# A change to a kernel

A Trainium2 kernel in Tile. Each change is traced through the code before it is run; then its result is given, and at the end why.

## The inputs

The reference program's inputs, by name, type and shape:

~~~text
L0_attn_x: float32 [8, 1024, 512]
L0_attn_W1: float32 [512, 3072]
L0_attn_b1: float32 [3072]
L0_attn_W2: float32 [1024, 512]
L0_attn_b2: float32 [512]
L0_attn_init_h: float32 [1024]
L0_ffn_gate_w: float32 [512, 32]
L0_ffn_shared_gate_w: float32 [512, 1024]
L0_ffn_shared_up_w: float32 [512, 1024]
L0_ffn_shared_down_w: float32 [1024, 512]
L0_ffn_routed_gate_w: float32 [32, 512, 1024]
L0_ffn_routed_up_w: float32 [32, 512, 1024]
L0_ffn_routed_down_w: float32 [32, 1024, 512]
~~~

## The kernel

This version passes the check below. Parts that the changes do not touch are left out, as marked.

~~~python
from contextlib import ExitStack
import concourse.bass as bass
import concourse.tile as tile
from concourse import mybir
from concourse.masks import make_identity
from concourse._compat import with_exitstack
FP = mybir.dt.float32
I32 = mybir.dt.int32
AF = mybir.ActivationFunctionType
ALU = mybir.AluOpType
AX = mybir.AxisListType
ET = mybir.EngineType
DRAM = bass.MemoryType.DRAM
PSUM = bass.MemoryType.PSUM
P = 128
T = 512
NT = T // P
BL = 32
NA = P // BL
C = 384
CT = C // P
WIDTHS = (
# ... lines 23 to 25 left out
EPS = 1e-5
# ... lines 27 to 44 left out
):
    nc = tc.nc
    B, S, H = x.shape
    N = B * S
    DI = init_h.shape[0]
    E, _, I = rgate_w.shape
    KH = H // P
    NJ = DI // P
    NI = I // P
    NTILE = N // P
    NCHUNK = N // T
    CPS = S // T
    assert len(WIDTHS) == E and max(WIDTHS) <= C and list(WIDTHS) == sorted(WIDTHS, reverse=True)
    KOV = -(-(N - WIDTHS[-1]) // C)
    least = [sum(w + 1 for w in WIDTHS[E - m :]) for m in range(1, E + 1)]
    MAXOV = max(m + 1 + (N - n) // C for m, n in enumerate(least) if n <= N)
    NCOL = (E + MAXOV) * CT
    HA = H // NA
    xf = x.rearrange("b s h -> (b s) h")
    of = out.rearrange("b s h -> (b s) h")
    const = ctx.enter_context(tc.tile_pool(name="const", bufs=1))
    dram = ctx.enter_context(tc.tile_pool(name="dram", bufs=1, space=DRAM))
    xnd = dram.tile([N, H], FP, name="xnd")
    rec1 = dram.tile([N + 1, H], FP, name="rec1")
    rec2 = dram.tile([N + 1, 3 * H], FP, name="rec2")
    def work(name):
        return pools["work"].tile([P, 512], FP, tag="w", name=name)
    pools = {}
    ident = const.tile([P, P], FP, name="ident")
    make_identity(nc, ident)
    ones = const.tile([P, P], FP, name="ones")
    nc.vector.memset(ones, 1.0)
    upper = const.tile([P, P], FP, name="upper")
# ... lines 78 to 82 left out
    def iota(name, n, step, base, cm=0):
        tf = const.tile([P, n], FP, name=name)
        def fill():
            ti = const.tile([P, n], I32, name=name + "_i", tag="iota_i")
            nc.gpsimd.iota(ti, pattern=[[step, n]], base=base, channel_multiplier=cm)
            nc.vector.tensor_copy(tf, ti)
        later.append(fill)
        return tf
    NIO = max(NCOL, P)
# ... lines 92 to 95 left out
    wid = const.tile([P, E], FP, name="wid")
    def widths(first, last):
        for e in range(first, last):
            nc.vector.memset(wid[:, e : e + 1], float(WIDTHS[e]))
    tok = iota("tok", NTILE, P, 0, cm=1)
    mhalf = const.tile([P, NT], FP, name="mhalf")
    nc.vector.memset(mhalf, -0.5)
    gw = const.tile([P, KH, E], FP, name="gw")
    b2b = const.tile([P, H], FP, name="b2b")
    piece = const.tile([P, 1], FP, name="piece")
    carry = const.tile([P, NJ], FP, name="carry")
    rank = const.tile([P, NTILE], FP, name="rank")
    emax = const.tile([P, NTILE], FP, name="emax")
    ovexp = const.tile([P, MAXOV], I32, name="ovexp")
    nov = const.tile([P, 1], I32, name="nov")
    eid = const.tile([P, E], I32, name="eid")
    def expert(where):
        e = nc.values_load(
            where, engines=[ET.SP], min_val=0, max_val=E - 1,
            skip_runtime_bounds_check_because="the numbers of experts, or a count of them, clamped",
        )
        return [w[bass.ds(e, 1)].rearrange("o a b -> (o a) b") for w in (rgate_w, rup_w, rdown_w)]
    class Chunk:
        def __init__(self, alloc, alloc_w, name, cols, fours, width, w_src, whole=False, direct=True):
            self.whole = whole
            self.direct = direct
            self.alloc, self.alloc_w, self.name, self.w_src = alloc, alloc_w, name, w_src
            self.width, self.cols, self.fours = width, cols, fours
            self.wt, self.src = [], None
            self.tiles = [
                (t, min(P, width - t * P)) for t in range(-(-width // P))
            ]
        def weight(self, tag):
            q = "gud".index(tag)
            w = self.alloc_w([P, KH * I], f"{self.name}_w{tag}")
            w = w.rearrange("p (k f) -> p k f", k=(KH, KH, NI)[q])
            self.src = self.src or self.w_src()
            rows = "(k p) f -> p k f" if tag == "d" else "(p k) f -> p k f"
            nc.sync.dma_start(out=w, in_=self.src[q].rearrange(rows, p=P))
            self.wt.append(w)
        def weights(self):
            for tag in "gud":
                self.weight(tag)
# ... lines 139 to 156 left out
        def gather_rest(self):
            self.rest = []
            for t, n in self.tiles:
                r = self.alloc([P, 3 * H], "rest", f"{self.name}_rest{t}")
                nc.gpsimd.indirect_dma_start(
                    out=r[:n, :], out_offset=None, in_=rec2[:, :],
                    in_offset=bass.IndirectOffsetOnAxis(ap=self.cols(t)[:n, :], axis=0),
                )
                self.rest.append(r)
# ... lines 166 to 191 left out
            def down(j, h):
                for m in range(KH):
                    nc.tensor.matmul(
                        accs[m][:, :W], lhsT=wd[:, j, m * P : (m + 1) * P], rhs=h[:, :W],
                        start=(j == 0), stop=(j == NI - 1),
                    )
# ... lines 198 to 233 left out
        def store(self):
            nb = -(-self.width // BL)
            self.y = ydram[next(yturn) % len(ydram)]
            rows = self.y.rearrange("(b c) (a d) -> a c b d", c=BL, a=NA)
            for a in range(NA):
                nc.sync.dma_start(
                    out=rows[a, :, :nb, :],
                    in_=self.yT[a * BL : (a + 1) * BL, :nb].rearrange("p b m r -> p b (m r)"),
                )
        def fetch(self):
            rows, self.y = self.y, []
            for t, n in self.tiles:
                y = self.alloc([P, H], "y", f"{self.name}_y{t}")
                nc.sync.dma_start(out=y[:n, :], in_=rows[t * P : t * P + n, :])
                self.y.append(y)
        def sums(self, t):
            if t >= len(self.tiles):
                return
            n = self.tiles[t][1]
            name, alloc, r = self.name, self.alloc, self.rest[t]
            z = r[:n, 2 * H :]
            if self.direct:
# ... lines 256 to 260 left out
                nc.vector.tensor_tensor(z, y[:n, :], z, ALU.add)
            else:
                zv = z.rearrange("p (m a r) -> p m a r", a=NA, r=BL)
                y = self.y[t][:n, :].rearrange("p (a m r) -> p m a r", a=NA, r=BL)
                nc.vector.tensor_tensor(zv, y, zv, ALU.add)
            sg = alloc([P, H], "s", f"{name}_s{t}")
            nc.scalar.activation(sg[:n, :], z, AF.Sigmoid)
            self.gate = getattr(self, "gate", {})
            self.gate[t] = z, sg
        def bias(self, t):
            if t < len(self.tiles):
                n, r = self.tiles[t][1], self.rest[t]
                nc.vector.tensor_tensor(r[:n, H : 2 * H], r[:n, H : 2 * H], b2b[:n, :], ALU.add)
        def finish(self, t):
            if t >= len(self.tiles):
                return
            n, col, r = self.tiles[t][1], self.cols(t), self.rest[t]
            z, sg = self.gate[t]
            nc.vector.tensor_tensor(z, z, sg[:n, :], ALU.mult)
            nc.vector.tensor_tensor(z, z, r[:n, H : 2 * H], ALU.mult)
            nc.vector.tensor_tensor(z, z, r[:n, :H], ALU.add)
            nc.gpsimd.indirect_dma_start(
                out=of[:, :], out_offset=bass.IndirectOffsetOnAxis(ap=col[:n, :], axis=0),
                in_=z, in_offset=None, bounds_check=N - 1, oob_is_err=False,
            )
    accs = []
    ydram = [dram.tile([C, H], FP, name=f"ydram{q}") for q in range(3)]
    yturn = iter(range(E))
    NW = 7
    turn = iter(range(3 * E))
    def alloc_w(shape, name):
        i = next(turn) % NW
        return pools["wa" if i < 4 else "wb"].tile(shape, FP, tag=f"w{i}", name=name)
    def alloc2(shape, tag, name):
        bufs = {"xs": 2 * CT, "xsT": 2, "sig": 2, "h": 3, "y": 3, "s": 2, "yT": 2, "rest": CT + 2}
        pool = pools["in" if tag in ("xs", "xsT") else "by"]
        return pool.tile(shape, FP, tag=tag, name=name, bufs=bufs[tag])
    chunks = [
        Chunk(
            alloc2, alloc_w, f"e{e}",
            lambda t, e=e: pools["idx"][:, e * CT + t : e * CT + t + 1],
            lambda t, b, e=e: pools["fours"][:, b, e * CT + t : e * CT + t + 1],
            WIDTHS[e], lambda e=e: expert(eid[0:1, e : e + 1]), e == 0, e == E - 1,
        )
        for e in range(E)
    ]
    NP = DI // (2 * P)
    JOBS = [
# ... lines 309 to 312 left out
    JC = len(JOBS)
    SC = 7 * JC
    NJOB = NCHUNK * JC
    HT = T // 2
    KQ = KH // 2
# ... lines 318 to 320 left out
    sdram = [dram.tile([P, 4 * KQ * P], FP, name=f"sdram{q}") for q in range(JC)]
    c1 = ExitStack()
    hp = c1.enter_context(tc.tile_pool(name="hp", bufs=1))
    xp = c1.enter_context(tc.tile_pool(name="xp", bufs=5))
    op = c1.enter_context(tc.tile_pool(name="op", bufs=1))
    sm = c1.enter_context(tc.tile_pool(name="sm", bufs=2))
    one = c1.enter_context(tc.tile_pool(name="one", bufs=1))
    ps_u = c1.enter_context(tc.tile_pool(name="ps_u", bufs=1, space=PSUM))
    pools["work"] = c1.enter_context(tc.tile_pool(name="ps_p", bufs=1, space=PSUM))
    order = ExitStack()
    order.enter_context(tc.manual_schedule())
    cj = ExitStack()
    jp = cj.enter_context(tc.tile_pool(name="jp", bufs=2, side="right"))
    ps_b = cj.enter_context(tc.tile_pool(name="ps_b", bufs=3, space=PSUM, side="right"))
    ps_x = cj.enter_context(tc.tile_pool(name="ps_x", bufs=1, space=PSUM, side="right"))
    now = 0
    steps = {}
    def at(slot, what, *args):
        assert slot >= now
        steps.setdefault(slot, []).append(lambda: what(*args))
    xnTs = {}
    class Prep:
        def __init__(self, c):
            self.c = c
            self.xs = {}
        def load(self, t):
            i = self.c * NT + t
            x_t = xp.tile([P, H], FP, tag="x", name=f"x{i}")
            nc.sync.dma_start(out=x_t, in_=xf[i * P : (i + 1) * P, :])
            self.xs[t] = x_t
        def stats(self, t):
            i = self.c * NT + t
            if t == 0:
                self.mv = sm.tile([P, NT, 2], FP, tag="mv", name=f"mv{self.c}")
                self.rs = sm.tile([P, NT], FP, tag="rs", name=f"rs{self.c}")
            st = sm.tile([P, 6], FP, tag="st", name=f"st{i}")
            nc.vector.bn_stats(st, self.xs[t])
            nc.vector.bn_aggr(self.mv[:, t, :], st)
        def variance(self, t, n):
            nc.vector.tensor_scalar(
                self.rs[:, t : t + n], self.mv[:, t : t + n, 1], EPS, None, ALU.add
            )
        def spread(self, t, n):
            rs = self.rs[:, t : t + n]
            nc.gpsimd.tensor_tensor(rs, rs, mhalf[:, :n], ALU.pow)
        def keep(self):
            rows = slice(self.c * T, (self.c + 1) * T)
            nc.sync.dma_start(out=rec2[rows, :H], in_=xf[rows, :])
        def normal(self, t):
            nc.vector.tensor_scalar(
                self.xs[t], self.xs[t], self.mv[:, t, 0:1], self.rs[:, t : t + 1],
                ALU.subtract, ALU.mult,
            )
        def store(self, t):
            i = (self.c * NT + t) * P
            nc.sync.dma_start(out=xnd[i : i + P, :], in_=self.xs[t])
        def pieces(self, t):
            i = (self.c * NT + t) * P
            x = self.xs[t] = xp.tile([P, NA, H // NA], FP, tag="x", name=f"xq{self.c * NT + t}")
            rows = xnd[i : i + P, :].rearrange("(b c) (a d) -> a c b d", c=BL, a=NA)
            for a in range(NA):
                nc.sync.dma_start(out=x[a * BL : (a + 1) * BL, :, :], in_=rows[a])
        def turn(self, t):
            if t == 0:
                xnTs[self.c] = jp.tile([P, KH, T], FP, tag="xnT", name=f"xnT{self.c}")
            nc.vector.transpose(
                xnTs[self.c][:, :, t * P : (t + 1) * P].rearrange("p k (b c) -> p b k c", c=BL),
                self.xs[t].rearrange("p b (r k) -> p b k r", k=KH),
            )
        def again(self, t):
            i = (self.c * NT + t) * P
            self.xs[t] = xp.tile([P, H], FP, tag="x", name=f"xr{self.c * NT + t}")
            nc.sync.dma_start(out=self.xs[t], in_=xnd[i : i + P, :])
        def transpose(self, t):
            if t == 0:
                xnTs[self.c] = jp.tile([P, KH, T], FP, tag="xnT", name=f"xnT{self.c}")
            if t > 1:
                tp = work(f"tp{self.c * NT + t}")
            else:
                tp = ps_x.tile([P, 512], FP, tag=f"x{t}", name=f"tp{t}")
# ... lines 401 to 408 left out
        def router(self):
            lgp = work(f"lgp{self.c}")
            for k in range(KH):
                nc.tensor.matmul(
                    lgp[k * E : (k + 1) * E, :], lhsT=gw[:, k, :], rhs=xnTs[self.c][:, k, :],
                    start=True, stop=True, tile_position=(0, k * E),
                )
            self.lgT = xp.tile([P, T], FP, tag="x", name=f"lgT{self.c}")
            nc.scalar.copy(self.lgT, lgp)
        def logits(self):
            self.ps = work(f"lgt{self.c}")
            for t in range(NT):
                nc.tensor.transpose(
                    self.ps[:, t * P : (t + 1) * P], self.lgT[:, t * P : (t + 1) * P], ident
                )
        def choose(self):
# ... lines 425 to 429 left out
            self.top = top = sm.tile([P, NT], FP, tag="top", name=f"top{c}")
            nc.vector.tensor_reduce(top, lg, AX.X, ALU.max)
            oh = sm.tile([P, NT, E], FP, tag="oh", name=f"oh{c}")
# ... lines 433 to 435 left out
            nc.vector.tensor_tensor(
                oh, oh, desc.unsqueeze(1).to_broadcast([P, NT, E]), ALU.mult
            )
            nc.vector.tensor_reduce(emax[:, c * NT : (c + 1) * NT], oh, AX.X, ALU.max)
        def score(self):
            self.sc = sm.tile([P, NT], FP, tag="sc", name=f"sc{self.c}")
            nc.scalar.activation(self.sc, self.top, AF.Sigmoid)
        def scale(self, t):
            i = self.c * NT + t
            xn = self.xs.pop(t)
            nc.vector.tensor_scalar(xn, xn, self.sc[:, t : t + 1], None, ALU.mult)
            at(now + 2, lambda: nc.sync.dma_start(out=rec1[i * P : (i + 1) * P, :], in_=xn))
        def plan(self, g):
            g += 50 if self.c == 1 else 0
            for t in range(NT):
                at(g + 2 + 2 * t, self.load, t)
                at(g + 16 + 2 * t, self.stats, t)
                at(g + 32 + 2 * t, self.normal, t)
                at(g + 35 + 2 * t, self.store, t)
                at(g + 43 + 2 * t, self.pieces, t)
                at(g + 50 + 2 * t, self.turn, t)
                at(g + 72 + 2 * t, self.again, t)
                at(g + 86 + t, self.scale, t)
            at(g + 12, self.keep)
            at(g + 24, self.variance, 0, NT)
            at(g + 28, self.spread, 0, NT)
            at(g + 66, self.router)
            at(g + 72, self.logits)
            at(g + 76, self.choose)
            at(g + 80, self.score)
# ... lines 466 to 468 left out
    vrow = const.tile([4 * NJ, P], FP, name="vrow")
# ... lines 470 to 472 left out
    def load(n):
        p, kind = JOBS[n % JC]
        src, base = cols[kind]
        base += p * 2 * P
        w = natural[n] = jp.tile([P, KH, 2 * P], FP, tag="nat", name=f"nat{n}", bufs=4)
        nc.sync.dma_start(
            out=w, in_=src[:, base : base + 2 * P].rearrange("(p k) f -> p k f", p=P)
        )
# ... lines 481 to 483 left out
    def zero_rows():
        for a in range(NA):
            nc.vector.memset(piece[a * BL : (a + 1) * BL, :], float(a))
        nc.sync.dma_start(out=b2b, in_=b2.unsqueeze(0).to_broadcast([P, H]))
        zrow = op.tile([1, H], FP, tag="ea", name="zrow")
        nc.vector.memset(zrow, 0.0)
        nc.gpsimd.dma_start(out=rec1[N : N + 1, :], in_=zrow)
        for q in range(3):
            nc.gpsimd.dma_start(out=rec2[N : N + 1, q * H : (q + 1) * H], in_=zrow)
    at(30, zero_rows)
    at(4, later[0])
# ... lines 495 to 498 left out
    def blocks(n):
        w = natural[n]
        return [w[:, k : k + KQ, m : m + P] for m in (0, P) for k in (0, KQ)]
    sums = {}
    def sum_tile(n):
        sums[n] = jp.tile([P, 4, KQ, P], FP, tag="sums", name=f"sums{n}", bufs=3)
    def combine(n, q):
# ... lines 506 to 509 left out
        if q == 0:
            nc.gpsimd.tensor_tensor(s[:, 0], A21, A22, ALU.add)
        elif q == 1:
            nc.vector.tensor_tensor(s[:, 1], s[:, 0], A11, ALU.subtract)
        elif q == 3:
            nc.gpsimd.tensor_tensor(s[:, 3], A12, s[:, 1], ALU.subtract)
        else:
            nc.vector.tensor_tensor(s[:, 2], A11, A21, ALU.subtract)
    def save(n):
        nc.sync.dma_start(
            out=sdram[n % JC][:, :], in_=sums[n].rearrange("p s k f -> p (s k f)")
        )
    def fetch(n):
        sum_tile(n)
        nc.sync.dma_start(
            out=sums[n].rearrange("p s k f -> p (s k f)"), in_=sdram[n % JC][:, :]
        )
    for n in range(NJOB):
        if n >= 3:
            at(7 * (n - 2) + 2, load, n)
        if n >= JC:
            at(7 * (n - 2) + 4, fetch, n)
        else:
            for q, s in ((0, 0), (1, 2), (2, 3), (3, 4)):
                at(7 * n + s, combine, n, q)
            at(7 * n + 10, save, n)
    tsum = {}
    def t_sum(c, q):
        b = xnTs[c]
        B11, B12, B21, B22 = (
            b[:, k : k + KQ, m : m + HT] for k in (0, KQ) for m in (0, HT)
        )
        o = jp.tile([P, KQ, HT], FP, tag=f"t{q}", name=f"t{q}_{c}", bufs=1)
        l, r = {
            1: lambda: (B12, B11), 2: lambda: (B22, tsum[c, 1]),
            3: lambda: (B22, B12), 4: lambda: (B21, tsum[c, 2]),
        }[q]()
        nc.vector.tensor_tensor(o, l, r, ALU.subtract)
        tsum[c, q] = o
    for c in range(1, NCHUNK):
        for q, s in ((1, -5), (2, -2), (3, 3), (4, 8)):
            at(SC * c + s, t_sum, c, q)
    outs, banks = {}, {}
    def out_of(n):
        c, q = divmod(n, JC)
        p, kind = JOBS[q]
        outs[n] = jp.tile([P, 2, T], FP, tag="out", name=f"{kind}{c}_{p}", bufs=7)
        return outs[n]
    def bias(n, block):
        p, kind = JOBS[n % JC]
        col = "hfi".index(kind) * NJ + 2 * p + block
        return vec[:, col : col + 1]
    def plain(n, s):
        kind = JOBS[n % JC][1]
        for m in (s, s + 1) if s == 6 else (s,):
            block, k = divmod(m, KH)
            if k == 0:
                banks[n, block] = ps_b.tile([P, 512], FP, tag="b", name=f"b{block}_{n}")
# ... lines 568 to 572 left out
            if k == KH - 1:
                o = outs[n] if block else out_of(n)
                if kind in "gu":
                    nc.scalar.copy(o[:, block, :], ps)
                else:
                    nc.scalar.activation(o[:, block, :], ps, AF.Identity, bias=bias(n, block))
    def multiply(name, n):
        c = n // JC
        kind = JOBS[n % JC][1]
        A11, A12, A21, A22 = blocks(n)
        S = sums.get(n)
        b = xnTs[c]
        def B(k, m):
            return b[:, k * KQ : (k + 1) * KQ, m * HT : (m + 1) * HT]
# ... lines 587 to 596 left out
        if new:
            if bank == "b":
                ps = ps_b.tile([P, 512], FP, tag="b", name=f"b{n}")
            else:
                ps = ps_x.tile([P, 512], FP, tag=f"x{(n + (bank == 'a')) % 2}", name=f"{bank}{n}")
# ... lines 602 to 609 left out
        def part(tag, bufs):
            o = jp.tile([P, HT], FP, tag=tag, name=f"{tag}{n}", bufs=bufs)
            outs[n, tag] = o
            return o
        def evict(o, block):
            if block is None or kind in "gu":
                nc.scalar.copy(o, ps)
            else:
                nc.scalar.activation(o, ps, AF.Identity, bias=bias(n, block))
        if name == "P1":
            out_of(n)
# ... lines 621 to 623 left out
        def join(eng, out, *tags):
            l, r = (outs.pop((n, tag)) for tag in tags)
            at(now + 1, lambda: eng.tensor_tensor(out, l, r, ALU.add))
# ... lines 627 to 634 left out
            evict(part("c", 2), None)
            join(nc.vector, o[:, 0, HT:], "c", "u2")
        elif name == "P7":
            evict(part("u3", 2), 1)
            join(nc.vector if c == NCHUNK - 1 else nc.gpsimd, o[:, 1, HT:], "u3", "p5")
        elif name == "P4":
            evict(o[:, 1, :HT], 1)
            natural.pop(n)
    ORDER = (("P1", 0), ("P4", 2), ("P5", 0), ("P7", 1), ("P2", 0), ("P6", 0), ("P3", 0))
    rnn_h, ffn_h = {}, {}
    class Cell:
        def __init__(self, c, p):
            self.c, self.p = c, p
        def tmp(self, tag):
            return jp.tile([P, 2, T], FP, tag=tag, name=f"{tag}{self.c}_{self.p}", bufs=1)
        def low(self):
            n = JC * self.c + JOBS.index((self.p, "f"))
            self.f, self.i, self.h = (outs[n + q] for q in range(3))
            self.m = self.tmp("m")
            nc.vector.scalar_tensor_tensor(self.m, self.f, 0.0, self.i, ALU.min, ALU.min)
        def less(self, v):
            v = getattr(self, v)
            nc.gpsimd.tensor_tensor(v, self.m, v, ALU.subtract)
        def exp(self, v):
            v = getattr(self, v)
            nc.scalar.activation(v, v, AF.Exp)
        def weigh(self, v):
            v = getattr(self, v)
            nc.gpsimd.tensor_tensor(v, self.m, v, ALU.add)
        def total(self):
            self.d = self.tmp("d")
            nc.vector.tensor_tensor(self.d, self.i, self.f, ALU.add)
        def invert(self, s):
            nc.vector.reciprocal(self.d[:, s, :], self.d[:, s, :])
        def divide(self, v):
            v = getattr(self, v)
            nc.vector.tensor_tensor(v, v, self.d, ALU.mult)
        def sigmoid(self):
            self.e = self.tmp("m")
            nc.scalar.activation(self.e, self.h, AF.Sigmoid)
        def positive(self):
            nc.scalar.activation(self.h, self.h, AF.Relu)
        def value(self):
            nc.vector.scalar_tensor_tensor(self.h, self.e, 0.5, self.h, ALU.min, ALU.add)
        def weighed(self):
            nc.vector.tensor_tensor(self.f, self.f, self.h, ALU.mult)
        def scan(self, s):
            c, p = self.c, self.p
            j = 2 * p + s
            if s == 0:
                rnn_h[c, p] = hp.tile([P, 2, T], FP, tag="r", name=f"h{c}_{p}", bufs=5)
            h = rnn_h[c, p]
            start = ginit if c % CPS == 0 else carry
            nc.vector.tensor_tensor_scan(
                h[:, s, :], self.i[:, s, :], self.f[:, s, :], start[:, j : j + 1],
                ALU.mult, ALU.add,
            )
            if (c + 1) % CPS:
                nc.vector.tensor_copy(carry[:, j : j + 1], h[:, s, T - 1 : T])
        def plan(self):
            g = SC * self.c + 7 * JOBS.index((self.p, "f"))
            for slot, what, *args in (
                (24, self.low), (25, self.less, "f"), (25, self.less, "i"),
                (27, self.exp, "m"), (29, self.exp, "f"), (31, self.exp, "i"),
                (32, self.weigh, "f"), (33, self.weigh, "i"), (37, self.total),
                (38, self.invert, 0), (39, self.sigmoid), (40, self.positive),
                (41, self.invert, 1), (43, self.value), (44, self.weighed),
                (45, self.divide, "f"), (46, self.divide, "i"),
                (47, self.scan, 0), (48, self.scan, 1),
            ):
                at(g + slot, what, *args)
    class Hidden:
        def __init__(self, c, p):
            self.c, self.p = c, p
            self.n = JC * c + JOBS.index((p, "g"))
        def sigmoid(self):
            self.sig = jp.tile([P, 2, T], FP, tag="m", name=f"ssig{self.c}_{self.p}", bufs=1)
            nc.scalar.activation(self.sig, outs[self.n], AF.Sigmoid)
        def silu(self):
            nc.vector.tensor_tensor(self.sig, self.sig, outs[self.n], ALU.mult)
        def up(self):
            h = hp.tile([P, 2, T], FP, tag="s", name=f"sh{self.c}_{self.p}", bufs=6)
            nc.vector.tensor_tensor(h, self.sig, outs[self.n + 1], ALU.mult)
            ffn_h[self.c, self.p] = h
        def plan(self):
            g = 7 * self.n
            at(g + 25, self.sigmoid)
            at(g + 28, self.silu)
            at(g + 30, self.up)
    for c in range(NCHUNK):
        if c + 1 < NCHUNK:
            Prep(c + 1).plan(SC * c)
        for p in range(NP):
            Cell(c, p).plan()
            Hidden(c, p).plan()
    HC = H // 2
    UNIT = ("P1", "P2", "P6", "P5", "P7", "P3", "P4")
    tdram = {}
    def out_block(half, k, m):
        w = (W2, sdown_w)[half].rearrange("(q k p) f -> p q k f", k=2, p=P)
        return w[:, :, k, m * HC : (m + 1) * HC]
    def out_tile(name):
        return op.tile([P, NP, HC], FP, tag="wo", name=name, bufs=3)
    out_blks = {}
    def out_load(half, k, m):
        tag, bufs = (("r", 5), ("s", 6))[half]
        w = hp.tile([P, NP, HC], FP, tag=tag, name=f"wo{half}_{k}{m}", bufs=bufs)
        nc.sync.dma_start(out=w, in_=out_block(half, k, m))
        out_blks.setdefault(half, []).append(w)
    def out_sum(half, q):
        B11, B12, B21, B22 = out_blks[half][:4]
        l, r = {
            1: lambda: (B12, B11), 3: lambda: (B22, B12),
            2: lambda: (B22, out_blks[half][4]), 4: lambda: (B21, out_blks[half][5]),
        }[q]()
        o = out_tile(f"ot{half}_{q}")
        nc.vector.tensor_tensor(o, l, r, ALU.subtract)
        if q in (1, 2):
            out_blks[half].append(o)
        d = tdram[half, q] = dram.tile([P, NP * HC], FP, name=f"tdram{half}_{q}")
        at(now + 3, lambda: nc.sync.dma_start(out=d[:, :], in_=o.rearrange("p q f -> p (q f)")))
    for half, (a, b) in enumerate(((6, 18), (14, 40))):
        for k in range(4):
            at(a + 2 * k, out_load, half, *divmod(k, 2))
        for k, q in enumerate((1, 2, 4, 3)):
            at(b + 5 * k, out_sum, half, q)
    units = [(c, half) for c in range(NCHUNK) for half in range(2)]
    out_w, out_s = {}, {}
    out_next = iter([(u, name) for u in units for name in UNIT])
    def out_fetch():
        u, name = next(out_next, (None, None))
        if u is None:
            return
        half = u[1]
        o = out_w[u, name] = out_tile(f"w{name}_{half}")
        if name in ("P1", "P2", "P3"):
            k, m = {"P1": (0, 0), "P2": (1, 0), "P3": (1, 1)}[name]
            nc.sync.dma_start(out=o, in_=out_block(half, k, m))
        else:
            q = {"P5": 1, "P6": 2, "P7": 3, "P4": 4}[name]
            nc.sync.dma_start(out=o.rearrange("p q f -> p (q f)"), in_=tdram[half, q][:, :])
    HALF = 2 * P
    def out_part(c, half, p):
        h = (rnn_h, ffn_h)[half][c, p]
        return [h[:, k, m * HALF : (m + 1) * HALF] for m in range(2) for k in range(2)]
    def out_combine(c, half, q, p):
        if p == 0:
            out_s[q] = op.tile([P, NP, HALF], FP, tag=f"s{q}", name=f"s{q}_{c}_{half}")
        A11, A12, A21, A22 = out_part(c, half, p)
        o = out_s[q][:, p, :]
        eng, l, r, op_ = {
            1: lambda: (nc.gpsimd, A21, A22, ALU.add),
            2: lambda: (nc.vector, out_s[1][:, p, :], A11, ALU.subtract),
            3: lambda: (nc.gpsimd, A11, A21, ALU.subtract),
            4: lambda: (nc.vector, A12, out_s[2][:, p, :], ALU.subtract),
        }[q]()
        eng.tensor_tensor(o, l, r, op_)
    for c in range(NCHUNK):
        g = SC * (c + 1)
        fast = c == NCHUNK - 1
        for p in range(NP):
            for q in range(1, 5):
                if p == NP - 1:
                    slot = (1, 2, 4, 6)[q - 1]
                else:
                    slot = (110, 112, 122, 132)[q - 1] + p - SC
                at(g + slot, out_combine, c, 0, q, p)
                if fast:
                    slot = (20, 22, 26, 30)[q - 1] + p // 2
                else:
                    slot = (42, 44, 52, 61)[q - 1] + p
                at(g + slot, out_combine, c, 1, q, p)
    def out_store(c, half, m, o):
        i = (c * NT + 2 * m) * P
        rows = rec2[i : i + 2 * P, (half + 1) * H : (half + 2) * H]
        nc.sync.dma_start(out=rows.rearrange("(q p) f -> p q f", p=P), in_=o)
    def project_out():
        for n, u in enumerate(units):
            c, half = u
            chain, side = (
                ps_u.tile([P, 2, HC], FP, tag=f"u{(n + k) % 2}", name=f"u{k}_{n}")
                for k in range(2)
            )
            o = [op.tile([P, 2, H], FP, tag=f"o{m}", name=f"o{half}_{c}_{m}") for m in range(2)]
            part = {}
            def evict(name, ps):
                t = part[name] = op.tile([P, 2, HC], FP, tag="e" + name[0], name=f"{name}_{n}")
                nc.scalar.copy(t, ps)
            for name in UNIT:
                w = out_w.pop((u, name))
                ps = side if name in ("P2", "P5", "P3") else chain
                for q in range(2):
                    for p in range(NP):
                        if name in ("P1", "P2", "P4"):
                            lhs = out_part(c, half, p)[{"P1": 0, "P2": 1, "P4": 3}[name]]
                        else:
                            lhs = out_s[{"P5": 1, "P6": 2, "P7": 3, "P3": 4}[name]][:, p, :]
                        nc.tensor.matmul(
                            ps[:, q, :], lhsT=lhs[:, q * P : (q + 1) * P], rhs=w[:, p, :],
                            start=(q == 0 and p == 0 and name in ("P1", "P2", "P5")),
                            stop=(p == NP - 1),
                            skip_group_check=True,
                        )
                        if q == 1 and p == NP - 1:
                            if name == "P1":
                                evict("a1", ps)
                            elif name == "P2":
                                nc.vector.tensor_tensor(o[0][:, :, :HC], ps, part["a1"], ALU.add)
                            elif name == "P6":
                                evict("a2", ps)
                            elif name == "P5":
                                evict("b5", ps)
                            elif name == "P7":
                                nc.scalar.copy(o[1][:, :, HC:], ps)
                                nc.gpsimd.tensor_tensor(
                                    o[1][:, :, HC:], o[1][:, :, HC:], part["b5"], ALU.add
                                )
                            elif name == "P3":
                                nc.vector.tensor_tensor(o[0][:, :, HC:], ps, part["a2"], ALU.add)
                                at(now + 2, out_store, c, half, 0, o[0])
                            else:
                                nc.scalar.copy(o[1][:, :, :HC], ps)
                                at(now + 2, out_store, c, half, 1, o[1])
                            out_fetch()
                        yield
    class Dispatch:
        G = 16
        def big(self, shape, name):
            return xp.tile(shape, FP, tag="x", name=name)
        def bc(self, ap, n):
            return ap.unsqueeze(2).to_broadcast([P, ap.shape[1], n])
        def rep(self, ap, n):
            return ap.unsqueeze(1).to_broadcast([P, n, ap.shape[1]])
        run = None
        oos = []
        def ranks(self, q):
            G = self.G
# ... lines 872 to 878 left out
            if self.run is None:
                nc.vector.memset(prev[:, 0, :], 0.0)
            else:
                nc.vector.tensor_copy(prev[:, 0, :], self.run)
            for i in range(1, G):
# ... lines 884 to 888 left out
            self.run = sm.tile([P, E], FP, name=f"run{q}", tag="run")
# ... lines 890 to 896 left out
            nc.tensor.matmul(
                ps, lhsT=ones, rhs=prev.rearrange("p t e -> p (t e)"), start=False, stop=True
            )
            yield
            yield
            nc.vector.tensor_tensor(
                prev, ps.rearrange("p (t e) -> p t e", t=G), oh, ALU.mult
            )
            yield
# ... lines 906 to 908 left out
            if q + G == NTILE:
                self.totals = work("cps")
                nc.tensor.matmul(
                    self.totals[:, :E], lhsT=ones, rhs=self.run, start=True, stop=True
                )
                nc.tensor.matmul(
                    self.totals[:E, E : E + 1], lhsT=self.run, rhs=ones[:, :1],
                    start=True, stop=True,
                )
                yield
                yield
        def places(self):
            one, ps = self.one, self.totals
            def col(name):
                return one.tile([E, 1], FP, name=name)
            def row(name, n=E):
                return one.tile([E, n], FP, name=name)
            def total(of, name):
                c = col(name)
                nc.vector.tensor_reduce(c, of, AX.X, ALU.add)
                return c
            key, keyp, cnt = row("key"), col("keyp"), col("cnt")
            nc.vector.scalar_tensor_tensor(
                key, ps[:E, :E], float(E), desc[:E, :], ALU.mult, ALU.add
            )
            nc.vector.tensor_copy(cnt, ps[:E, E : E + 1])
            nc.vector.scalar_tensor_tensor(
                keyp, cnt, float(E), descp[:E, :], ALU.mult, ALU.add
            )
            gt = row("gt")
            nc.vector.tensor_scalar(gt, key, keyp[:, 0:1], None, ALU.is_gt)
            pos = total(gt, "pos")
            yield
            at_pos = row("at_pos")
            nc.vector.tensor_scalar(at_pos, iot[:E, :E], pos[:, 0:1], None, ALU.is_equal)
            nc.vector.tensor_tensor(gt, at_pos, wid[:E, :], ALU.mult)
            we = total(gt, "we")
            rest = col("left")
            nc.vector.tensor_tensor(rest, cnt, we, ALU.subtract)
            ov = row("ov", KOV)
            nc.vector.tensor_scalar(ov, thr[:E, :], rest[:, 0:1], None, ALU.is_lt)
            extra = total(ov, "extra")
            yield
            terms = self.big([E, 4 * E + 1], "terms")
            for q, (of, by) in enumerate(
                ((ident[:E, :E], pos), (ident[:E, :E], we), (upper[:E, :E], extra), (at_pos, descp))
            ):
                nc.vector.tensor_scalar(
                    terms[:, q * E : (q + 1) * E], of, by[:E, 0:1], None, ALU.mult
                )
            nc.vector.tensor_copy(terms[:, 4 * E :], extra)
            for _ in range(4):
                yield
            ps = work("terms")
            nc.tensor.matmul(
                ps[:, : 4 * E + 1], lhsT=ones[:E, :], rhs=terms, start=True, stop=True
            )
            nc.tensor.matmul(
                ps[:E, 4 * E + 1 : 4 * E + 2], lhsT=upper[:E, :E], rhs=extra, start=True, stop=True
            )
            for _ in range(3):
                yield
            rows = self.big([P, 4 * E + 1], "rows")
            nc.vector.tensor_copy(rows, ps[:, : 4 * E + 1])
            incl = col("incl")
            nc.vector.tensor_tensor(incl, ps[:E, 4 * E + 1 : 4 * E + 2], extra, ALU.add)
            le = row("le", MAXOV)
            nc.vector.tensor_scalar(le, iot[:E, :MAXOV], incl[:, 0:1], None, ALU.is_ge)
            self.where = where = one.tile([P, E], FP, name="where")
            nc.vector.scalar_tensor_tensor(
                where, rows[:, 2 * E : 3 * E], float(E), rows[:, :E], ALU.mult, ALU.add
            )
            nc.vector.scalar_tensor_tensor(
                where, where, 512.0, rows[:, E : 2 * E], ALU.mult, ALU.add
            )
            nc.vector.tensor_scalar(
                eid, rows[:, 3 * E : 4 * E], -1.0, float(E), ALU.mult, ALU.add
            )
            nc.vector.tensor_copy(nov, rows[:, 4 * E :])
            for _ in range(4):
                yield
            ps = work("le")
            nc.tensor.matmul(ps[:, :MAXOV], lhsT=ones[:E, :], rhs=le, start=True, stop=True)
            for _ in range(3):
                yield
            nc.vector.tensor_scalar(ovexp, ps[:, :MAXOV], float(E - 1), None, ALU.min)
            yield
        def slots(self):
            one, G = self.one, self.G
            where = one.tile([P, NTILE], FP, name="wheres")
            for q in range(0, NTILE, G):
# ... lines 1000 to 1003 left out
                yield
                nc.vector.tensor_tensor(oh, oh, self.rep(self.where, G), ALU.mult)
                yield
                nc.vector.tensor_reduce(where[:, q : q + G], oh, AX.X, ALU.add)
                yield
            def integer(name, src, *by):
                i = one.tile([P, NTILE], I32, name=name + "_i", tag="int", bufs=2)
                nc.vector.tensor_scalar(i, src, *by)
                f = one.tile([P, NTILE], FP, name=name, tag="as" + name)
                nc.vector.tensor_copy(f, i)
                return f
            both = one.tile([P, NTILE], I32, name="both")
# ... lines 1016 to 1019 left out
            )
            far = integer("far", both, 14, None, ALU.logical_shift_right)
            yield
            nc.vector.tensor_scalar(far, far, float(E), float(C), ALU.add, ALU.mult)
            nc.vector.tensor_tensor(far, far, width, ALU.subtract)
            nc.vector.tensor_scalar(place, place, float(C), None, ALU.mult)
            nc.vector.tensor_tensor(far, far, place, ALU.subtract)
            nc.vector.tensor_tensor(width, rank, width, ALU.is_ge)
            yield
            nc.vector.tensor_tensor(far, far, width, ALU.mult)
            nc.vector.tensor_tensor(far, far, place, ALU.add)
            nc.vector.tensor_tensor(far, far, rank, ALU.add)
            slot = one.tile([P, NTILE], I32, name="slot")
            nc.vector.tensor_copy(slot, far)
            yield
            col = integer("place", slot, 7, None, ALU.logical_shift_right)
            lo = integer("width", slot, P - 1, None, ALU.bitwise_and)
            nc.vector.scalar_tensor_tensor(col, lo, float(NCOL), col, ALU.mult, ALU.add)
            self.cell = one.tile([P, NTILE], I32, name="cell")
            nc.vector.tensor_copy(self.cell, col)
            yield
        NTAB = 8
        def clear(self):
            self.tabs = [
                dram.tile([P * NCOL, 1], FP, name=f"tab{k}") for k in range(self.NTAB)
            ]
            empty = self.big([P, NCOL], "empty")
            nc.vector.memset(empty, float(N))
            for tab in self.tabs:
                nc.sync.dma_start(out=tab.rearrange("(p c) o -> p (c o)", p=P), in_=empty)
        def enter(self, i):
            nc.gpsimd.indirect_dma_start(
                out=self.tabs[i % self.NTAB][:, :],
                out_offset=bass.IndirectOffsetOnAxis(ap=self.cell[:, i : i + 1], axis=0),
                in_=tok[:, i : i + 1], in_offset=None,
            )
        def collect(self):
            n = self.NTAB // 2
            self.two = [self.big([P, 2, NCOL], f"two{k}") for k in range(n)]
            for k, tab in enumerate(self.tabs):
                nc.sync.dma_start(
                    out=self.two[k // 2][:, k % 2, :],
                    in_=tab.rearrange("(p c) o -> p (c o)", p=P),
                )
        def merge(self, which):
            two = self.two
            if which < 2:
                nc.vector.tensor_tensor(two[which], two[which], two[which + 2], ALU.min)
            elif which == 2:
                nc.vector.tensor_tensor(two[0], two[0], two[1], ALU.min)
            else:
                nc.vector.tensor_tensor(two[0][:, 0, :], two[0][:, 0, :], two[0][:, 1, :], ALU.min)
                nc.vector.tensor_copy(pools["idx"], self.two[0][:, 0, :])
                self.table = dram.tile([P, NCOL], FP, name="table")
                nc.sync.dma_start(out=self.table[:, :], in_=two[0][:, 0, :])
        def numbers(self, half):
            f = self.big([P, 2, NCOL], f"number{half}")
            rows = self.table.rearrange("(b c) q -> c b q", c=BL)[:, 2 * half : 2 * half + 2, :]
            for a in range(NA):
                nc.sync.dma_start(out=f[a * BL : (a + 1) * BL, :, :], in_=rows)
            at(now + 3, lambda: nc.vector.tensor_scalar(
                pools["fours"][:, 2 * half : 2 * half + 2, :], f, float(NA), piece[:, 0:1],
                ALU.mult, ALU.add,
            ))
    for t in range(NT):
# ... lines 1085 to 1094 left out
    vec = const.tile([P, 4 * NJ], FP, name="vec")
# ... lines 1096 to 1098 left out
    ginit = const.tile([P, NJ], FP, name="ginit")
    ge = const.tile([P, NJ], FP, name="ge")
    nc.vector.tensor_scalar(ge, h0, 0.0, None, ALU.min)
    nc.scalar.activation(ge, ge, AF.Exp)
    nc.vector.tensor_scalar(ginit, ge, 1.0, None, ALU.add)
    nc.vector.reciprocal(ginit, ginit)
    nc.vector.tensor_tensor(ge, ge, ginit, ALU.mult)
    nc.vector.scalar_tensor_tensor(ginit, h0, 0.0, ge, ALU.max, ALU.add)
    at(8, first.keep)
# ... lines 1108 to 1111 left out
    for t in range(NT):
        at(15 + t, first.scale, t)
    d = Dispatch()
    d.one = one
    GC = d.G // NT
    def spread_out(gen):
        if next(gen, gen) is not gen:
            at(now + 1, spread_out, gen)
    at(SC + 100, d.clear)
# ... lines 1121 to 1134 left out
        for half in range(2):
# ... lines 1136 to 1138 left out
    PER = len(UNIT) * NP * 2
    END = SC * NCHUNK + 18
    RATE = 7 / 3
    filled = 0
    def due(slot):
        c, s = divmod(slot, SC)
        if c == 0:
            return 0
        s -= 1
        if c == NCHUNK:
            return int(2 * (c - 1) * PER + min(max(RATE * s, 0), 2 * PER))
        part = min(max(s / 62, 0), 1) + min(max((s - 62) / 74, 0), 1)
        return int((2 * (c - 1) + part) * PER)
    for k in range(3):
        at(SC - 12 + 2 * k, out_fetch)
    for now in range(END):
        name, back = ORDER[now % 7]
# ... lines 1156 to 1162 left out
        while filled < due(now):
            next(fill)
            filled += 1
    cj.close()
    ix = ctx.enter_context(tc.tile_pool(name="ix", bufs=1, side="right"))
    pools["idx"] = ix.tile([P, NCOL], I32, name="idx")
    pools["fours"] = ix.tile([P, NA, NCOL], I32, name="fours")
    c2 = ExitStack()
    pools["wa"] = c2.enter_context(
        tc.tile_pool(name="wa", bufs=1, side="right", reuse_waits="tile")
    )
    pools["in"] = c2.enter_context(
        tc.tile_pool(name="in2", bufs=2, side="right", reuse_waits="tile")
    )
    ps_w = ctx.enter_context(
        tc.tile_pool(name="ps_w", bufs=4, space=PSUM, side="right", reuse_waits="tile")
    )
    chunks[0].weight("g")
    k = 0
    while filled < 2 * NCHUNK * PER:
        now += 1
        for step in steps.pop(now, ()):
            step()
        while filled < due(now):
            next(fill)
            filled += 1
        k += 1
        if k in (6, 26):
            chunks[0].weight("ud"[k // 26])
    next(fill, None)
    while steps:
        now += 1
        for step in steps.pop(now, ()):
            step()
    pools["work"] = ps_w
    for t in range(CT):
        chunks[0].transpose(t)
    c1.close()
    pools["acc"] = ctx.enter_context(
        tc.tile_pool(name="ps_acc", bufs=4, space=PSUM, reuse_waits="tile")
    )
    for m in range(KH):
        acc = pools["acc"].tile([P, H], FP, tag="acc", name=f"acc{m}")
        nc.vector.memset(acc, 0.0)
        accs.append(acc)
    with ExitStack() as c3:
        pools["wb"] = c3.enter_context(tc.tile_pool(name="wb", bufs=1, reuse_waits="tile"))
        pools["by"] = c3.enter_context(tc.tile_pool(name="by", bufs=2, reuse_waits="tile"))
        chunks[1].weights()
        chunks[1].gather_in()
        for e, chunk in enumerate(chunks):
            between = {j: [] for j in range(NI)}
            if e:
# ... lines 1216 to 1218 left out
                for t in range(CT):
                    between[1 + t].append(lambda t=t: before.bias(t))
                    between[3 + t].append(lambda t=t: before.sums(t))
                    between[4 + t].append(lambda t=t: before.finish(t))
# ... lines 1223 to 1231 left out
            if e == E - 1:
                for t in range(CT):
                    between[7].append(lambda t=t: chunk.bias(t))
            chunk.compute(between)
        for step in (chunks[-1].sums, chunks[-1].finish):
# ... lines 1237 to 1240 left out
    with tc.tile_pool(name="wo", bufs=3) as wo, tc.tile_pool(name="so", bufs=3) as so:
# ... lines 1242 to 1245 left out
        with tc.For_i(0, n, 1) as i:
            ci = so.tile([P, CT], I32, tag="ci", name="ci")
            nc.vector.tensor_copy(ci, pools["idx"][:, bass.ds(i * CT + E * CT, CT)])
            cf = so.tile([P, NA, CT], I32, tag="cf", name="cf")
            nc.vector.tensor_copy(cf, pools["fours"][:, :, bass.ds(i * CT + E * CT, CT)])
            def alloc(shape, tag, name):
                return so.tile(shape, FP, tag=tag, name=name)
            chunk = Chunk(
                alloc, lambda shape, name: wo.tile(shape, FP, tag="w", name=name), "ov",
# ... lines 1255 to 1263 left out
            for t in range(CT):
                chunk.bias(t)
                chunk.sums(t)
                chunk.finish(t)
_INS = [
# ... lines 1269 to 1272 left out
_OUTS = [((8, 1024, 512), "float32")]
def kernel(**inputs):
# ... lines 1275 to 1281 left out
    for name in _INS:
        a = _np.ascontiguousarray(inputs[name])
        arrays[f"in_{name}_dram"] = a
        args.append(nc.dram_tensor(f"in_{name}_dram", a.shape, _mybir.dt.from_np(a.dtype), kind="ExternalInput").ap())
    for i, (shape, dtype) in enumerate(_OUTS):
        dt = _mybir.dt.from_np(_np.dtype(dtype))
        args.append(nc.dram_tensor(f"out_{i}_dram", shape, dt, kind="ExternalOutput").ap())
    with _tile.TileContext(nc) as tc:
        tile_kernel(tc, *args)
    r = _run(nc, [arrays], core_ids=[0])
    got = tuple(r.results[0][f"out_{i}_dram"] for i in range(len(_OUTS)))
    return got[0]
~~~

## The check

Each version is built for the chip and then run in the instruction-level simulator with its race detector on. The run must end, and the outputs must be finite and agree with the reference within bounds. A version can fail by a data race, a semaphore race, a deadlock, NaN or inf, wrong values, a read of memory that it has not written, or a refusal by the build. The simulator fills memory that was never written with NaN and refuses most reads of bytes that still belong to an earlier tile. Tile gives a tile its slot at its first write; tiles of one tag take their slots in the order in which the code first writes them, while other ready work may be reordered; a deadlock over slots is found when the kernel is built. The race detector takes semaphore waits and drains, with what follows from them, as order. Queue order serves between TensorE's matmuls and transposes, except in the row-tile case below; on another engine it does not order a compute instruction's write after an earlier compute instruction's read, whatever the distance. It also counts as data races, when nothing orders them, two engines on one PSUM bank and 32-partition quadrant, reads included; two matmuls from different row tiles of one tiling mode into one bank and quadrant; and two Pool instructions in which different Q7 cores both read or both write the same 16 partitions, the cores being counted from each operand's start partition. A wait on an engine's compute instruction covers its earlier compute instructions. Most reads of SBUF or PSUM bytes last written under another tensor's name are refused, padding included.

## Change 1, to the kernel above

~~~diff
--- before.py
+++ after.py
@@ -530,7 +530,7 @@
         if n >= JC:
             at(7 * (n - 2) + 4, fetch, n)
         else:
-            for q, s in ((0, 0), (1, 2), (2, 3), (3, 4)):
+            for q, s in ((0, 0), (2, 2), (1, 4), (3, 7)):
                 at(7 * n + s, combine, n, q)
             at(7 * n + 10, save, n)
     tsum = {}
@@ -647,28 +647,29 @@
             self.c, self.p = c, p
         def tmp(self, tag):
             return jp.tile([P, 2, T], FP, tag=tag, name=f"{tag}{self.c}_{self.p}", bufs=1)
-        def low(self):
+        def size(self, v, tag):
             n = JC * self.c + JOBS.index((self.p, "f"))
             self.f, self.i, self.h = (outs[n + q] for q in range(3))
-            self.m = self.tmp("m")
-            nc.vector.scalar_tensor_tensor(self.m, self.f, 0.0, self.i, ALU.min, ALU.min)
-        def less(self, v):
-            v = getattr(self, v)
-            nc.gpsimd.tensor_tensor(v, self.m, v, ALU.subtract)
+            t = self.tmp(tag)
+            setattr(self, "l" + v, t)
+            nc.scalar.activation(t, getattr(self, v), AF.Abs)
         def exp(self, v):
             v = getattr(self, v)
-            nc.scalar.activation(v, v, AF.Exp)
-        def weigh(self, v):
+            nc.scalar.activation(v, v, AF.Exp, scale=-1.0)
+        def log(self, v):
             v = getattr(self, v)
-            nc.gpsimd.tensor_tensor(v, self.m, v, ALU.add)
-        def total(self):
-            self.d = self.tmp("d")
-            nc.vector.tensor_tensor(self.d, self.i, self.f, ALU.add)
-        def invert(self, s):
-            nc.vector.reciprocal(self.d[:, s, :], self.d[:, s, :])
-        def divide(self, v):
-            v = getattr(self, v)
-            nc.vector.tensor_tensor(v, v, self.d, ALU.mult)
+            nc.scalar.activation(v, v, AF.Ln, bias=ones[:, 0:1])
+        def difference(self):
+            self.d = d = self.lf
+            nc.vector.tensor_tensor(d, d, self.li, ALU.subtract)
+        def less(self):
+            d = self.d
+            nc.vector.scalar_tensor_tensor(d, self.i, 0.0, d, ALU.min, ALU.add)
+        def more(self):
+            d = self.d
+            nc.vector.scalar_tensor_tensor(d, self.f, 0.0, d, ALU.min, ALU.subtract)
+        def gate(self, v, sign):
+            nc.scalar.activation(getattr(self, v), self.d, AF.Sigmoid, scale=sign)
         def sigmoid(self):
             self.e = self.tmp("m")
             nc.scalar.activation(self.e, self.h, AF.Sigmoid)
@@ -694,13 +695,12 @@
         def plan(self):
             g = SC * self.c + 7 * JOBS.index((self.p, "f"))
             for slot, what, *args in (
-                (24, self.low), (25, self.less, "f"), (25, self.less, "i"),
-                (27, self.exp, "m"), (29, self.exp, "f"), (31, self.exp, "i"),
-                (32, self.weigh, "f"), (33, self.weigh, "i"), (37, self.total),
-                (38, self.invert, 0), (39, self.sigmoid), (40, self.positive),
-                (41, self.invert, 1), (43, self.value), (44, self.weighed),
-                (45, self.divide, "f"), (46, self.divide, "i"),
-                (47, self.scan, 0), (48, self.scan, 1),
+                (24, self.size, "f", "d"), (25, self.exp, "lf"), (26, self.size, "i", "m"),
+                (28, self.exp, "li"), (29, self.log, "lf"), (31, self.log, "li"),
+                (32, self.difference), (33, self.less), (34, self.more),
+                (36, self.gate, "i", 1.0), (37, self.gate, "f", -1.0),
+                (39, self.sigmoid), (40, self.positive),
+                (42, self.value), (43, self.weighed), (45, self.scan, 0), (47, self.scan, 1),
             ):
                 at(g + slot, what, *args)
     class Hidden:
@@ -760,13 +760,22 @@
             at(b + 5 * k, out_sum, half, q)
     units = [(c, half) for c in range(NCHUNK) for half in range(2)]
     out_w, out_s = {}, {}
+    far_turn = iter(range(2 * len(UNIT)))
     out_next = iter([(u, name) for u in units for name in UNIT])
     def out_fetch():
         u, name = next(out_next, (None, None))
         if u is None:
             return
         half = u[1]
-        o = out_w[u, name] = out_tile(f"w{name}_{half}")
+        if "far" in pools:
+            turn = next(far_turn)
+            if turn % 5 < 2:
+                o = pools["far"].tile([P, NP, HC], FP, tag="far", name=f"far{turn}")
+            else:
+                o = out_tile(f"w{name}_{half}")
+            out_w[u, name] = o
+        else:
+            o = out_w[u, name] = out_tile(f"w{name}_{half}")
         if name in ("P1", "P2", "P3"):
             k, m = {"P1": (0, 0), "P2": (1, 0), "P3": (1, 1)}[name]
             nc.sync.dma_start(out=o, in_=out_block(half, k, m))
@@ -957,7 +966,7 @@
                     terms[:, q * E : (q + 1) * E], of, by[:E, 0:1], None, ALU.mult
                 )
             nc.vector.tensor_copy(terms[:, 4 * E :], extra)
-            for _ in range(4):
+            for _ in range(9):
                 yield
             ps = work("terms")
             nc.tensor.matmul(
@@ -1177,6 +1186,9 @@
     ps_w = ctx.enter_context(
         tc.tile_pool(name="ps_w", bufs=4, space=PSUM, side="right", reuse_waits="tile")
     )
+    pools["far"] = c1.enter_context(tc.tile_pool(name="far", bufs=2, side="right"))
+    for _ in range(2):
+        out_fetch()
     chunks[0].weight("g")
     k = 0
     while filled < 2 * NCHUNK * PER:
~~~

### Trace

1. The hunks in order.
 - Hunk 1: `combine` in the first chunk runs q=0, 2, 1, 3 at offsets 0, 2, 4, 7. It touches tag "sums" (3 slots), "nat" (4 slots) and `sdram`.
 - Hunk 2: `Cell` replaces low/less/weigh/total/invert/divide by size/exp/log/difference/less/more/gate. It touches tags "m" and "d" (1 slot each), the "out" tiles f and i, and `ones`.
 - Hunk 3: slot plan of `Cell`.
 - Hunk 4: `out_fetch` alternates between a pool "far" and tag "wo", indexed by `far_turn`.
 - Hunk 5: `places` yields nine times, not four, before the "terms" matmul.
 - Hunk 6: pool "far", 2 slots, right side, entered on c1, with two extra fetches.

2. Does the new order break the chain in `combine`? q=1 reads `s[:, 0]` (written by q=0), q=3 reads `s[:, 1]` (written by q=1), q=2 reads only A11 and A21. The order 0, 2, 1, 3 keeps both.
 `save` stays at 7n+10, after 7n+7. The "nat" slot is overwritten by `load(n+4)` at 7(n+2)+2 = 7n+16, also later. For n=0 the steps fall at 0, 2, 4, 7, save 10, reload 16.
 At the end of chunk 0, "sums" is taken by JC-3, JC-2, JC, JC-1, JC+1. JC+1 (slot 7JC-3) takes JC-2's place, whose save is at 7JC-4. Order holds. Whether a left-out line drops `natural[n]` before 7n+7 is not printed; the printed pop, in `multiply` for "P4", has back 2, so slot 7n+15.

3. Is the new arithmetic the same function? Old: i = e^m(1+e^-i), f = e^m(1+e^-f), each over their sum. So i becomes sigmoid(sp(-i) - sp(-f)), and f its complement, with sp(-v) = ln(1+e^-|v|) - min(v,0).
 New: lf = ln(1+exp(-|f|)), li likewise; d = lf - li; `less` gives min(i,0)+d; `more` gives min(f,0) - that = sp(-i) - sp(-f). `gate` i with scale 1.0, f with -1.0. They agree. For large |v| the exp goes to 0 and the log to 0, so nothing overflows.

4. Are reads and in-place writes ordered? Abs of f at 24, of i at 26; `less` reads i at 33, `more` reads f at 34; `gate` overwrites i at 36 and f at 37. `weighed` reads f at 43, the scans follow at 45 and 47. All name tiles, so Tile supplies the semaphores, including the ScalarE chain lf through exp and log.
 Job i's last printed eviction is P4 of n+1 at 7(n+3)+1 = 7n+22, before 26. `outs[n+2]` exists from `out_of` at 7n+14 in `multiply` (7n+17 where `plain` serves the job), before 24. `sigmoid` at 39 still precedes `positive` at 40, and `value` at 42 follows both.
 The bias `ones[:, 0:1]` is a [128,1] SBUF operand, filled by memset at the start. The Trainium skill names ScalarE scale and bias as immediates or per-partition pointers, so both forms are legal.

5. Can the single slots of "m" and "d" deadlock? Old "m" lives: 24 to 33 and 39 to 43; new: 26 to 32 and 39 to 42, inside the old ones. `Hidden`, which shares "m", keeps its slots, so whatever interleaving the JOBS lines give fits as it did.
 "d" was 37 to 46 and is now 24 to 37. A cell owns three consecutive jobs, so two cells start at least 21 slots apart; the next "d" begins at 45 or later. No overlap on the first, a middle or the last cell. The "out" tiles end at 47 instead of 48, so their ring only loosens.

6. Does the far/wo rotation keep slot order? A fetch runs when a product's eighth matmul is issued, after three prefetches, so three weights are outstanding.
 At END-1, `due` gives 30·56 + int(7/3·16) = 1680 + 37. Four products of unit 30 are done, and 3+210+4 = 217 of 224 fetches are used. Seven remain, turns 0 to 6, within `range(14)`.
 Turns 0, 1 go to far (P1, P2 of the last unit). Turns 2, 3, 4 come after P7, P3, P4 of unit 30 and take those products' "wo" slots in turn. Turns 5, 6 come after P1 and P2 of unit 31 and take the two far slots. Each reuse follows its last matmul in issue, so no write waits on a later instruction. After that `next(out_next, (None, None))` returns early, so a closed pool is never asked.

7. Who used far's bytes before? The area was `jp`, closed by `cj.close()` after slot END-1 = SC·NCHUNK+17. The latest printed `jp` step, if a pair's g job is third last to second last of the chunk, is `up` at about SC+16 of the last chunk, and the cells end earlier by the new plan. So no later-issued reader holds far's first DMA; Tile orders it after the release.
 Pool nesting: ix, wa, in, then far on the right; c1 closes far first, and it is on top. Nothing is entered on that side between.

8. Does the space suffice? far adds 8192 bytes. E=32 follows from `tile_position=(0, k * E)` with KH=4; `between[7]` needs I of at least 1024.
 Taking I=1024: hp 45056, op 40960, xp 10240, wa 65536, far 8192; in about 24576 if xs is [128,512] and xsT [128,4,384]; ix at least 3180. Sum about 197740 of 212992, the skill's usable size.
 The remainder, about 15250, must hold const (near 7.7 KB), sm (near 1.6 KB) and one (near 3.3 KB). The shapes of `gather_in`, `ranks` and others are left out, so the exact total cannot be formed. It comes out close, but no overrun is shown.

9. Do five more yields break `places`? `terms` is written before them and read after; the PSUM tile "terms" is taken only after them, so the one-slot "w" is not held longer. `totals` was read before the first yield.
 The last Prep ends near SC·14+90, so no later Prep tile of tag "x" is pushed into the gap. The lines that start `slots` after `places` are left out; where they set a fixed slot, `self.where` could be late. That stays open, without evidence against it.

10. Forecast. Algebra, tag lives, fetch rotation and pool nesting all close. The riskiest new access is the far DMA over former `jp` bytes, closed by `cj.close()` after the last step on `jp`. What remains are the tight space total and the unseen scheduling of `slots`, which would show as a build failure. A pass is the expectation.

Verdict before the run: it passes the check (chance of passing: 77 in 100).

### Result

The version passed the check.

## Why change 1 passed

A near version deadlocked:

~~~text
DeadlockException: Deadlock detected!
Tile sums21_985 (needed by I-986, InstDMACopy from kernel.py::524) is waiting for a slot of tag 'sums' of pool 'jp' (bufs=3); all of that tag's slots are held by sums18_913, sums19_962, sums20_941.
If the tiles on a line above must be live at the same time, raise bufs= for their tag or give some of them another tag.
  line 1301, in kernel: with _tile.TileContext(nc) as tc:
~~~

From that version to this one:

~~~diff
--- before.py
+++ after.py
@@ -531,7 +531,7 @@
             at(7 * (n - 2) + 4, fetch, n)
         else:
-            for q, s in ((0, 0), (2, 2), (1, 5), (3, 8)):
+            for q, s in ((0, 0), (2, 2), (1, 4), (3, 7)):
                 at(7 * n + s, combine, n, q)
-            at(7 * n + 13, save, n)
+            at(7 * n + 10, save, n)
     tsum = {}
     def t_sum(c, q):
~~~

The tightest place is the end of the first chunk, where saving and refetching share `sums` with `bufs=3`. `JC` is 20 (five kinds, `NP` = 4). `combine` first writes sums18 at slot 126, `fetch` writes sums20 at 7·18+4 = 130, `combine` writes sums19 at 133, and `fetch` wants sums21 at 7·19+4 = 137. The slots are then held by 18, 19 and 20. The first of them to go is sums18, read last by `save` at 7·18+10 = 136, one slot before the fetch. So `at(7 * n + 10, save, n)` lets the fetch wait on a DMA already issued.

The near version has `save` at 7n+13, that is 139. The fetch of sums21 at 137 then stands before the save that frees sums18, so under `manual_schedule` it waits on a later instruction. Its message names exactly this: sums21 waiting, slots held by sums18, sums19 and sums20. The last `combine` at 7n+7 = 133 for n=18 still precedes the save at 136, so the new spacing does not need a later save. The rule, that a tile takes its slot at its first write and needs an earlier holder released, comes from the task's account of Tile and the message.

On a chip. No chip run of this version is shown, and a pass in the simulator leaves that open.

The trace in hindsight. The forecast was right. Step 2 decided it: JC-2's save at 7JC-4 = 136 comes before the JC+1 fetch at 7JC-3 = 137, the margin that the near version loses. The result settles the two doubts left open: the space total of step 8, and step 9's unseen start of `slots`, whose lines are left out. Step 2's pop at 7n+15 is `multiply`'s; the lines that say which routine serves the first chunk, and the pop in `plain`, if any, are left out, so that part rested on unseen lines. Step 8's sum (197740 bytes) adds up with ix at its least; const, sm and one stand outside it and were partly estimated.

To carry over. When steps that release a ring's slots move in a hand-ordered schedule, list the tag's first writes where two producers overlap, and check that the release of the first holder to go is issued before the write that needs its slot.
